# A change to a kernel

A Trainium2 kernel in Tile for eight cores. Each change is traced through the code before it is run; then its result is given, and at the end why.

## The inputs

From the reference program:

~~~python
kernel_name = 'mk_perceiver_d1_seqx_r2_4b3488'
~~~

The reference program's inputs, by name, type and shape, before any split over the cores:

~~~text
x: bfloat16 [32, 64, 512]
ctx_1024: bfloat16 [32, 1601, 512]
L0_xattn_w_sim: bfloat16 [1536]
L0_xattn_b_sim: bfloat16 [1]
L0_xattn_W_qv: bfloat16 [2048, 512]
L0_xattn_b_qv: bfloat16 [512]
L0_attn_Wq: bfloat16 [512, 512]
L0_attn_bq: bfloat16 [512]
L0_attn_Wk: bfloat16 [512, 512]
L0_attn_bk: bfloat16 [512]
L0_attn_Wv: bfloat16 [512, 512]
L0_attn_bv: bfloat16 [512]
L0_attn_Wm: bfloat16 [512, 512]
L0_attn_bm: bfloat16 [512]
L0_ffn_w_router: bfloat16 [8, 512]
L0_ffn_w1_stack: bfloat16 [8, 512, 512]
L0_ffn_w2_stack: bfloat16 [8, 512, 512]
L0_ffn_ws1: bfloat16 [1024, 512]
L0_ffn_ws2: bfloat16 [512, 1024]
~~~

## The kernel

This version passes the check below. Lines that stand in the diff are not repeated here, as marked.

~~~python
from contextlib import ExitStack
from concourse import mybir
import concourse.bass as bass
from concourse.masks import make_identity
BF = mybir.dt.bfloat16
F32 = mybir.dt.float32
A = mybir.AluOpType
AF = mybir.ActivationFunctionType
AX = mybir.AxisListType
G8 = [list(range(8))]
C8 = ("core_a", "core_b", "hbm")
def input_shard_spec():
    return {
        "x": (C8, None, None),
        "ctx_1024": (C8, None, None),
        "L0_ffn_w1_stack": (C8, None, None),
        "L0_ffn_w2_stack": (C8, None, None),
        "L0_ffn_ws1": (C8, None),
        "L0_ffn_ws2": (None, C8),
    }
class K:
    def b1(k, shape):
        return k.wk.tile(shape, BF, name="b1k", bufs=6)
    def b2(k, shape):
        return k.wk.tile(shape, BF, name="b2k", bufs=3)
def allgather(tc, every, mine):
    with tc.collective(replica_groups=G8, shared_outs=[every], sems=1) as cc:
        (recv,) = cc.sems
        inc = cc.remote_dma_broadcast_einops(every, mine, remote_sem=recv, repeat="R p f -> S p R f")
        cc.wait_inc(recv, inc, acquire=[every])
def ln_stats(nc, k, src):
    st = k.wk.tile([128, 6], F32, name="ln_st", bufs=2)
    mv = k.wk.tile([128, 2], F32, name="ln_mv", bufs=2)
    rs = k.wk.tile([128, 1], F32, name="ln_rs", bufs=2)
    nc.vector.bn_stats(out=st[:], in_=src)
    nc.vector.bn_aggr(out=mv[:], in_=st[:])
    nc.scalar.activation(rs[:], mv[:, 1:2], AF.Ln, bias=k.eps[:])
    nc.scalar.activation(rs[:], rs[:], AF.Exp, scale=-0.5)
    return mv, rs
def layernorm(nc, k, src, dst):
    mv, rs = ln_stats(nc, k, src)
    nc.vector.tensor_scalar(out=dst, in0=src, scalar1=mv[:, 0:1], scalar2=rs[:], op0=A.subtract, op1=A.mult)
    return mv, rs
def transpose4(nc, k, src, dst, eng):
    tp = k.ps.tile([128, 8, 128], BF, name="tp", bufs=2)
    for d in range(4):
        nc.tensor.transpose(tp[:, d, :], src[:, d * 128:(d + 1) * 128], k.idb[:])
    if eng == "v":
        nc.vector.tensor_copy(out=dst, in_=tp[:, 0:4, :])
    else:
        nc.scalar.copy(out=dst, in_=tp[:, 0:4, :])
def bank(k, i, dt=F32):
# ... lines 53 to 296 stand in the diff
    g = k.wk.tile([128, 8], F32, name="gg", bufs=2)
    gs = k.wk.tile([128, 1], F32, name="gs", bufs=2)
# ... lines 299 to 314 stand in the diff
                lhsT = k.rs[:, e * 4 + fb, cb * 128:cb * 128 + 128]
            else:
                lhsT = k.r1[:, e, cb * 512 + fb * 128:cb * 512 + fb * 128 + 128]
            nc.tensor.matmul(p[:, fb * 128:fb * 128 + 128], lhsT, s.hT[:, cb, :], start=(cb == 0), stop=(cb == 3))
    r = k.b1([128, 4, 128])
    nc.scalar.activation(r[:], p[:].rearrange("p (f t) -> p f t", f=4), AF.Relu)
    if kind == "s":
        u = k.ar.tile([128, 4, 128], BF, name="us%d%d" % (P, e), offset=O_US + (P * 2 + e) * 1024)
        nc.vector.tensor_tensor(out=u[:], in0=r[:], in1=r[:], op=A.mult)
    else:
        v = k.b1([128, 4, 128])
        nc.vector.tensor_tensor(out=v[:], in0=r[:], in1=s.G[:, e, :].unsqueeze(1).to_broadcast([128, 4, 128]), op=A.mult)
        u = k.ar.tile([128, 4, 128], BF, name="u%d%d" % (P, e), offset=O_U + (P * 8 + e) * 1024)
        nc.vector.tensor_tensor(out=u[:], in0=r[:], in1=v[:], op=A.mult)
    return u
def mm2_rhs(k, kind, e, fb, lo, hi):
    if kind == "s":
        return k.rs[:, e * 4 + fb, 512 + lo:512 + hi]
    return k.r2[:, e, fb * 512 + lo:fb * 512 + hi]
def emit_out(tc, nc, k, P, o, lo, hi):
    n = hi - lo
    s = k.st[P]
    ob = k.wk.tile([128, n], BF, name="o%d%d" % (P, lo))
    nc.vector.tensor_tensor(out=ob[:], in0=o, in1=s.x2[:, lo:hi], op=A.add)
    every = k.ar.tile([128, 8, n], BF, name="ev%d%d" % (P, lo), offset=O_WA + P * 8192 + lo * 16)
    allgather(tc, every[:], ob[:])
    for b in range(2):
        nc.sync.dma_start(out=k.out[:, :, :].rearrange("(r q b) i d -> q b i r d", q=2, b=2)[P, b][:, :, lo:hi], in_=every[64 * b:64 * b + 64])
O_C = (0, 13312, 26624, 39936)
O_CT = (53248, 66560, 79872, 53248)
O_OWN = 79872
O_WQV = 93184
O_WA = 109568
O_RS = 0
O_R2 = 16384
# ... lines 350 to 355 stand in the diff
    k.out = outs[0]
    with ExitStack() as es:
        wk = k.wk = es.enter_context(tc.tile_pool(name="wk", bufs=1))
        ar = k.ar = es.enter_context(tc.tile_pool(name="ar", bufs=1))
        k.ps = es.enter_context(tc.tile_pool(name="ps", bufs=1, space=bass.MemoryType.PSUM))
# ... lines 361 to 368 stand in the diff
        nc.vector.memset(k.eps[:], 1e-5)
        k.idf = wk.tile([128, 128], F32, name="idf")
        nc.gpsimd.tensor_copy(out=k.idf[:], in_=k.idb[:])
        k.onf = wk.tile([128, 128], F32, name="onf")
# ... lines 373 to 382 stand in the diff
            src = ins["ctx_1024"][b, 0:1536, :].rearrange("(p n) d -> p n d", p=128)
            if ha:
                nc.gpsimd.memset(c[64:128, 12, :], 0.0)
                nc.sync.dma_start(out=c[:, 6:12, :], in_=src[:, 6:12, :])
# ... lines 387 to 418 stand in the diff
        k.mask = wk.tile([128, 256], BF, name="mask")
        nc.gpsimd.memset(k.mask[:], 0.0)
# ... lines 421 to 478 stand in the diff
~~~

## The check

Each version is built for the chip and then run in the instruction-level simulator with its race detector on. The run must end, and the outputs must be finite and agree with the reference within bounds. A version can fail by a data race, a semaphore race, a deadlock, NaN or inf, wrong values, a read of memory that it has not written, or a refusal by the build. The simulator fills memory that was never written with NaN and refuses most reads of bytes that still belong to an earlier tile. Tile gives a tile its slot at its first write; tiles of one tag take their slots in the order in which the code first writes them, while other ready work may be reordered; a deadlock over slots is found when the kernel is built. The race detector takes semaphore waits and drains, with what follows from them, as order. Queue order serves between TensorE's matmuls and transposes, except in the row-tile case below; on another engine it does not order a compute instruction's write after an earlier compute instruction's read, whatever the distance. It also counts as data races, when nothing orders them, two engines on one PSUM bank and 32-partition quadrant, reads included; two matmuls from different row tiles of one tiling mode into one bank and quadrant; and two Pool instructions in which different Q7 cores both read or both write the same 16 partitions, the cores being counted from each operand's start partition. A wait on an engine's compute instruction covers its earlier compute instructions. Most reads of SBUF or PSUM bytes last written under another tensor's name are refused, padding included.

## Change 1, to the kernel above

~~~diff
--- before.py
+++ after.py
@@ -53,244 +53,276 @@
     return k.ps.tile([128, 512], F32, name="s%d" % i, bufs=1)
 def acc(k):
     return k.ps.tile([128, 512], F32, name="acc", bufs=2)
-def own_weights(nc, k, own, send):
-    jobs = []
-    for cb in range(4):
-        jobs.append((own[:, 4096 + cb * 128: 4096 + cb * 128 + 128], cb * 128))
-    for cb in range(4):
-        jobs.append((own[:, 4608 + cb * 128: 4608 + cb * 128 + 128], 512 + cb * 128))
-    for cb in range(4):
-        for fb in range(4):
-            jobs.append((own[:, fb * 512 + cb * 128: fb * 512 + cb * 128 + 128], 1024 + cb * 512 + fb * 128))
-    for fb in range(4):
-        for db in range(4):
-            jobs.append((own[:, 2048 + db * 512 + fb * 128: 2048 + db * 512 + fb * 128 + 128], 3072 + fb * 512 + db * 128))
-    for g in range(5):
-        tp = k.ps.tile([128, 8, 128], BF, name="tp", bufs=2)
-        for j in range(8):
-            nc.tensor.transpose(tp[:, j, :], jobs[g * 8 + j][0], k.idb[:])
-        d0 = jobs[g * 8][1]
-        nc.scalar.copy(out=send[:, d0:d0 + 1024].rearrange("p (a b) -> p a b", a=8), in_=tp[:])
-def stage1_pre(nc, k, P):
+OWN_JOBS = (
+    [(4096 + cb * 128, cb * 128) for cb in range(4)]
+    + [(4608 + cb * 128, 512 + cb * 128) for cb in range(4)]
+    + [(fb * 512 + cb * 128, 1024 + cb * 512 + fb * 128) for cb in range(4) for fb in range(4)]
+    + [(2048 + db * 512 + fb * 128, 3072 + fb * 512 + db * 128) for fb in range(4) for db in range(4)]
+)
+def own_group(nc, k, g):
+    tp = k.ps.tile([128, 8, 128], BF, name="tp", bufs=2)
+    for j in range(8):
+        o, _ = OWN_JOBS[g * 8 + j]
+        nc.tensor.transpose(tp[:, j, :], k.own[:, o:o + 128], k.idb[:])
+    d0 = OWN_JOBS[g * 8][1]
+    nc.scalar.copy(out=k.send[:, d0:d0 + 1024].rearrange("p (a b) -> p a b", a=8), in_=tp[:])
+def s1_ln(nc, k, P):
     s = k.st[P]
     s.h = k.wk.tile([128, 512], BF, name="h", bufs=2)
     s.mv, s.rs = layernorm(nc, k, k.x[:, P, :], s.h[:])
-    h3 = k.b1([128, 512])
-    nc.vector.tensor_tensor(out=h3[:], in0=s.h[:], in1=k.wsim[:, 1024:1536], op=A.mult)
-    nc.vector.tensor_tensor(out=h3[:], in0=h3[:], in1=k.wsim[:, 512:1024], op=A.add)
+def s1_xT(nc, k, P):
+    s = k.st[P]
+    s.xT = k.b1([128, 4, 128])
+    transpose4(nc, k, k.x[:, P, :], s.xT[:], "s")
+def s1_hT(nc, k, P):
+    s = k.st[P]
+    s.ft = k.wk.tile([128, 16, 128], BF, name="ft", bufs=2)
+    transpose4(nc, k, s.h, s.ft[:, 0:4, :], "s")
+def s1_h3(nc, k, P):
+    s = k.st[P]
+    s.h3 = k.b1([128, 512])
+    nc.vector.tensor_tensor(out=s.h3[:], in0=s.h[:], in1=k.wsim[:, 1024:1536], op=A.mult)
+    nc.vector.tensor_tensor(out=s.h3[:], in0=s.h3[:], in1=k.wsim[:, 512:1024], op=A.add)
+def s1_c1(nc, k, P):
+    s = k.st[P]
     s.c1 = k.wk.tile([128, 1], F32, name="c1", bufs=2)
     junk = k.b1([128, 512])
     nc.vector.scalar_tensor_tensor(out=junk[:], in0=s.h[:], scalar=1.0, in1=k.wsim[:, 0:512], op0=A.mult, op1=A.mult, accum_out=s.c1[:])
+def s1_w3(nc, k, P):
+    s = k.st[P]
     s.w3 = k.wk.tile([128, 16, 128], BF, name="w3", bufs=2)
     for q in range(2):
         tp = k.ps.tile([128, 8, 128], BF, name="tp", bufs=2)
         for j in range(8):
             kk = q * 8 + j
-            src = h3[:, (kk // 2) * 64:(kk // 2) * 64 + 64].rearrange("p (d two) -> p two d", two=2)[:, kk % 2, :]
+            src = s.h3[:, (kk // 2) * 64:(kk // 2) * 64 + 64].rearrange("p (d two) -> p two d", two=2)[:, kk % 2, :]
             for J in range(4):
                 nc.tensor.transpose(tp[32 * J:32 * J + 32, j, :], src, k.idb[:], tile_position=(0, 32 * J))
-        if q:
-            nc.vector.tensor_copy(out=s.w3[:, 8:16, :], in_=tp[:])
-        else:
-            nc.scalar.copy(out=s.w3[:, 0:8, :], in_=tp[:])
-    s.ft = k.wk.tile([128, 16, 128], BF, name="ft", bufs=2)
-    transpose4(nc, k, s.h, s.ft[:, 0:4, :], "v")
-def stage1_x(nc, k, P):
-    s = k.st[P]
-    xT = k.b1([128, 4, 128])
-    transpose4(nc, k, k.x[:, P, :], xT[:], "s")
-    if P == 0:
-        cs = acc(k)
-        for f in range(4):
-            nc.tensor.matmul(cs[:], k.onb[:], k.wqv[:, f, :], start=(f == 0), stop=(f == 3))
-        k.cs = k.wk.tile([128, 512], F32, name="cs")
-        nc.scalar.copy(out=k.cs[:], in_=cs[:])
+        nc.scalar.copy(out=s.w3[:, q * 8:q * 8 + 8, :], in_=tp[:])
+def s1_cs(nc, k):
+    cs = acc(k)
+    for f in range(4):
+        nc.tensor.matmul(cs[:], k.onb[:], k.wqv[:, f, :], start=(f == 0), stop=(f == 3))
+    k.cs = k.wk.tile([128, 512], F32, name="cs")
+    nc.scalar.copy(out=k.cs[:], in_=cs[:])
+def s1_zx(nc, k, P):
+    s = k.st[P]
     zx = acc(k)
     for f in range(4):
-        nc.tensor.matmul(zx[:], xT[:, f, :], k.wqv[:, f, :], start=(f == 0), stop=(f == 3))
+        nc.tensor.matmul(zx[:], s.xT[:, f, :], k.wqv[:, f, :], start=(f == 0), stop=(f == 3))
     s.xb = k.wk.tile([128, 512], F32, name="xb", bufs=2)
-    nc.vector.tensor_tensor(out=s.xb[:], in0=k.x[:, P, :], in1=k.bqv[:], op=A.add)
+    nc.gpsimd.tensor_tensor(out=s.xb[:], in0=k.x[:, P, :], in1=k.bqv[:], op=A.add)
     nm = k.wk.tile([128, 1], F32, name="nm", bufs=2)
     nc.vector.tensor_scalar(out=nm[:], in0=s.mv[:, 0:1], scalar1=s.rs[:], scalar2=-1.0, op0=A.mult, op1=A.mult)
     nc.vector.scalar_tensor_tensor(out=s.xb[:], in0=zx[:], scalar=s.rs[:], in1=s.xb[:], op0=A.mult, op1=A.add)
     nc.vector.scalar_tensor_tensor(out=s.xb[:], in0=k.cs[:], scalar=nm[:], in1=s.xb[:], op0=A.mult, op1=A.add)
 JN = (416, 416, 385, 384)
 NR = ((0, 6), (6, 13))
-def ctx_transpose(nc, k, b, ha):
+def s1_ct(nc, k, b, ha):
     lo, hi = NR[ha]
     nc.vector.transpose(out=k.ct[b][:, lo:hi, :].rearrange("p a b -> p (a b)").bitcast(F32), in_=k.c[b][:, lo:hi, :].rearrange("p a b -> p (a b)").bitcast(F32))
-def stage1(nc, k, P):
-    s = k.st[P]
-    cs = [k.c[2 * P], k.c[2 * P + 1]]
+def s1_S(nc, k, P, ha):
+    s = k.st[P]
     cts = [k.ct[2 * P], k.ct[2 * P + 1]]
-    S = [bank(k, J) for J in range(4)]
-    for ha in range(2):
-        lo = NR[ha][0]
-        for b in range(2):
-            ctx_transpose(nc, k, 2 * P + b, ha)
-        for kk in range(16):
-            for J in range(4):
-                hi = NR[ha][1] - (1 if ha and J == 3 else 0)
-                for b in range(2):
-                    mv = cts[b][32 * J:32 * J + 32, lo:hi, :].rearrange("p n (d j two) -> p n d j two", d=8, two=2)[:, :, kk // 2, :, kk % 2]
-                    nc.tensor.matmul(S[J][64 * b:64 * b + 64, lo * 32:hi * 32], s.w3[32 * J:32 * J + 32, kk, 64 * b:64 * b + 64], mv,
-                                     start=(kk == 0), stop=(kk == 15), tile_position=(32 * J, 64 * b))
+    if ha == 0:
+        s.S = [bank(k, J) for J in range(4)]
+    lo = NR[ha][0]
+    for kk in range(16):
+        for J in range(4):
+            hi = NR[ha][1] - (1 if ha and J == 3 else 0)
+            for b in range(2):
+                mv = cts[b][32 * J:32 * J + 32, lo:hi, :].rearrange("p n (d j two) -> p n d j two", d=8, two=2)[:, :, kk // 2, :, kk % 2]
+                nc.tensor.matmul(s.S[J][64 * b:64 * b + 64, lo * 32:hi * 32], s.w3[32 * J:32 * J + 32, kk, 64 * b:64 * b + 64], mv,
+                                 start=(kk == 0), stop=(kk == 15), tile_position=(32 * J, 64 * b))
+def s1_max(nc, k, P):
+    s = k.st[P]
     m4 = k.wk.tile([128, 4], F32, name="m4", bufs=2)
     for J in range(4):
-        nc.vector.tensor_reduce(out=m4[:, J:J + 1], in_=S[J][:, 0:JN[J]], axis=AX.X, op=A.max)
-    mx = k.wk.tile([128, 2], F32, name="mx", bufs=2)
-    nc.vector.tensor_reduce(out=mx[:, 0:1], in_=m4[:], axis=AX.X, op=A.max)
-    nc.vector.tensor_scalar(out=mx[:, 1:2], in0=mx[:, 0:1], scalar1=-1.0, scalar2=None, op0=A.mult)
-    Pm = k.wk.tile([128, 13, 4, 32], BF, name="Pm", bufs=1)
-    s4 = k.wk.tile([128, 4], F32, name="s4", bufs=2)
+        nc.vector.tensor_reduce(out=m4[:, J:J + 1], in_=s.S[J][:, 0:JN[J]], axis=AX.X, op=A.max)
+    s.mx = k.wk.tile([128, 2], F32, name="mx", bufs=2)
+    nc.vector.tensor_reduce(out=s.mx[:, 0:1], in_=m4[:], axis=AX.X, op=A.max)
+    nc.vector.tensor_scalar(out=s.mx[:, 1:2], in0=s.mx[:, 0:1], scalar1=-1.0, scalar2=None, op0=A.mult)
+def s1_exp(nc, k, P):
+    s = k.st[P]
+    s.Pm = k.wk.tile([128, 13, 4, 32], BF, name="Pm", bufs=1)
+    s.s5 = k.wk.tile([128, 5], F32, name="s5", bufs=2)
     for J in range(4):
-        n = JN[J] // 32
-        if J == 2:
-            nc.scalar.activation(Pm[:, 0:12, J, :], S[J][:, 0:384].rearrange("p (n j) -> p n j", j=32), AF.Exp, bias=mx[:, 1:2], accum_out=s4[:, J:J + 1])
-            e1 = k.wk.tile([128, 1], F32, name="e1", bufs=2)
-            nc.scalar.activation(e1[:], S[J][:, 384:385], AF.Exp, bias=mx[:, 1:2])
-            nc.vector.tensor_copy(out=Pm[:, 12, 2, 0:1], in_=e1[:])
-        else:
-            nc.scalar.activation(Pm[:, 0:n, J, :], S[J][:, 0:n * 32].rearrange("p (n j) -> p n j", j=32), AF.Exp, bias=mx[:, 1:2], accum_out=s4[:, J:J + 1])
+        n = (13, 13, 12, 12)[J]
+        nc.scalar.activation(s.Pm[:, 0:n, J, :], s.S[J][:, 0:n * 32].rearrange("p (n j) -> p n j", j=32), AF.Exp, bias=s.mx[:, 1:2], accum_out=s.s5[:, J:J + 1])
+    nc.scalar.activation(s.s5[:, 4:5], s.S[2][:, 384:385], AF.Exp, bias=s.mx[:, 1:2])
+def s1_pn(nc, k, P):
+    s = k.st[P]
+    nc.vector.tensor_copy(out=s.Pm[:, 12, 2, 0:1], in_=s.s5[:, 4:5])
     sm = k.wk.tile([128, 1], F32, name="sm", bufs=2)
-    nc.vector.tensor_reduce(out=sm[:], in_=s4[:], axis=AX.X, op=A.add)
-    nc.vector.tensor_tensor(out=sm[:], in0=sm[:], in1=e1[:], op=A.add)
+    nc.vector.tensor_reduce(out=sm[:], in_=s.s5[:], axis=AX.X, op=A.add)
     nc.vector.reciprocal(out=sm[:], in_=sm[:])
-    Pf = Pm[:].rearrange("p n j i -> p (n j i)")
-    nc.vector.tensor_scalar(out=Pf[:, 0:1601], in0=Pf[:, 0:1601], scalar1=sm[:], scalar2=None, op0=A.mult)
-    PT = k.wk.tile([128, 13, 128], BF, name="PT", bufs=1)
+    s.Pf = s.Pm[:].rearrange("p n j i -> p (n j i)")
+    nc.vector.tensor_scalar(out=s.Pf[:, 0:1601], in0=s.Pf[:, 0:1601], scalar1=sm[:], scalar2=None, op0=A.mult)
+def s1_PT(nc, k, P):
+    s = k.st[P]
+    s.PT = k.wk.tile([128, 13, 128], BF, name="PT", bufs=1)
     tp = k.ps.tile([128, 8, 128], BF, name="tp", bufs=2)
     for n in range(8):
-        nc.tensor.transpose(tp[:, n, :], Pf[:, n * 128:n * 128 + 128], k.idb[:])
-    nc.vector.tensor_copy(out=PT[:, 0:8, :], in_=tp[:])
+        nc.tensor.transpose(tp[:, n, :], s.Pf[:, n * 128:n * 128 + 128], k.idb[:])
+    nc.vector.tensor_copy(out=s.PT[:, 0:8, :], in_=tp[:])
     tp = k.ps.tile([128, 8, 128], BF, name="tp", bufs=2)
     for n in range(8, 12):
-        nc.tensor.transpose(tp[:, n - 8, :], Pf[:, n * 128:n * 128 + 128], k.idb[:])
-    nc.tensor.transpose(tp[0:65, 4, :], Pf[:, 1536:1601], k.idb[:])
-    nc.scalar.copy(out=PT[:, 8:12, :], in_=tp[:, 0:4, :])
-    nc.scalar.copy(out=PT[0:65, 12, :], in_=tp[0:65, 4, :])
+        nc.tensor.transpose(tp[:, n - 8, :], s.Pf[:, n * 128:n * 128 + 128], k.idb[:])
+    nc.tensor.transpose(tp[0:65, 4, :], s.Pf[:, 1536:1601], k.idb[:])
+    nc.scalar.copy(out=s.PT[:, 8:12, :], in_=tp[:, 0:4, :])
+    nc.scalar.copy(out=s.PT[0:65, 12, :], in_=tp[0:65, 4, :])
+def s1_hq(nc, k, P):
+    s = k.st[P]
+    cs = [k.c[2 * P], k.c[2 * P + 1]]
     hq = acc(k)
     for d in range(4):
         for b in range(2):
             for n in range(13):
                 kp = 128 if n < 12 else 65
-                nc.tensor.matmul(hq[:, d * 128 + b * 64:d * 128 + b * 64 + 64], cs[b][0:kp, n, d * 128:d * 128 + 128], PT[0:kp, n, b * 64:b * 64 + 64],
+                nc.tensor.matmul(hq[:, d * 128 + b * 64:d * 128 + b * 64 + 64], cs[b][0:kp, n, d * 128:d * 128 + 128], s.PT[0:kp, n, b * 64:b * 64 + 64],
                                  start=(n == 0), stop=(n == 12))
     nc.scalar.copy(out=s.ft[:, 4:8, :], in_=hq[:].rearrange("p (d t) -> p d t", d=4))
     nc.vector.tensor_tensor(out=s.ft[:, 8:12, :], in0=s.ft[:, 0:4, :], in1=s.ft[:, 4:8, :], op=A.mult)
-    L = k.wk.tile([128, 1], F32, name="L", bufs=2)
-    nc.vector.tensor_tensor(out=L[:], in0=mx[:, 0:1], in1=s.c1[:], op=A.add)
+def s1_b1(nc, k, P):
+    s = k.st[P]
+    s.L = k.wk.tile([128, 1], F32, name="L", bufs=2)
+    nc.vector.tensor_tensor(out=s.L[:], in0=s.mx[:, 0:1], in1=s.c1[:], op=A.add)
     dg = k.wk.tile([128, 128], F32, name="dg", bufs=2)
-    nc.vector.tensor_scalar(out=dg[:], in0=k.idf[:], scalar1=L[:], scalar2=None, op0=A.mult)
+    nc.vector.tensor_scalar(out=dg[:], in0=k.idf[:], scalar1=s.L[:], scalar2=None, op0=A.mult)
     lb = acc(k)
     nc.tensor.matmul(lb[:, 0:128], k.onf[:], dg[:], start=True, stop=True)
     bm = k.wk.tile([128, 2], F32, name="bmx", bufs=2)
-    nc.vector.tensor_reduce(out=bm[:], in_=lb[:, 0:128].rearrange("p (b i) -> p b i", b=2), axis=AX.X, op=A.max)
-    nc.vector.tensor_scalar(out=bm[:], in0=bm[:], scalar1=-1.0, scalar2=None, op0=A.mult)
-    Be = k.wk.tile([128, 2], BF, name="Be", bufs=2)
-    nc.vector.memset(Be[:], 0.0)
-    nc.scalar.activation(Be[0:64, 0:1], L[0:64, :], AF.Exp, bias=bm[0:64, 0:1])
-    nc.scalar.activation(Be[64:128, 1:2], L[64:128, :], AF.Exp, bias=bm[64:128, 1:2])
+    nc.vector.tensor_reduce(out=bm[:], in_=lb[:, 0:128].rearrange("p (b i) -> p b i", b=2), axis=AX.X, op=A.max, negate=True)
+    s.Be = k.wk.tile([128, 2], BF, name="Be", bufs=2)
+    nc.vector.memset(s.Be[:], 0.0)
+    nc.scalar.activation(s.Be[0:64, 0:1], s.L[0:64, :], AF.Exp, bias=bm[0:64, 0:1])
+    nc.scalar.activation(s.Be[64:128, 1:2], s.L[64:128, :], AF.Exp, bias=bm[64:128, 1:2])
+def s1_b2(nc, k, P):
+    s = k.st[P]
     hc = acc(k)
     for d in range(4):
-        nc.tensor.matmul(hc[:, d * 2:d * 2 + 2], s.h[:, d * 128:d * 128 + 128], Be[:], start=True, stop=True)
-    nc.tensor.matmul(hc[:, 8:10], k.onb[:], Be[:], start=True, stop=True)
+        nc.tensor.matmul(hc[:, d * 2:d * 2 + 2], s.h[:, d * 128:d * 128 + 128], s.Be[:], start=True, stop=True)
+    nc.tensor.matmul(hc[:, 8:10], k.onb[:], s.Be[:], start=True, stop=True)
     rb = k.wk.tile([128, 2], F32, name="rb", bufs=2)
     nc.vector.reciprocal(out=rb[:], in_=hc[:, 8:10])
     hcs = k.wk.tile([128, 4, 2], F32, name="hcs", bufs=2)
     nc.vector.tensor_tensor(out=hcs[:], in0=hc[:, 0:8].rearrange("p (d b) -> p d b", b=2), in1=rb[:].unsqueeze(1).to_broadcast([128, 4, 2]), op=A.mult)
     nc.vector.tensor_tensor(out=s.ft[:, 12:16, :].rearrange("p d (b i) -> p d b i", b=2), in0=s.ft[:, 0:4, :].rearrange("p d (b i) -> p d b i", b=2),
                             in1=hcs[:].unsqueeze(3).to_broadcast([128, 4, 2, 64]), op=A.mult)
+def s1_z(nc, k, P):
+    s = k.st[P]
     z = acc(k)
     for n, f in enumerate([12, 13, 14, 15, 4, 5, 6, 7, 8, 9, 10, 11]):
         nc.tensor.matmul(z[:], s.ft[:, f, :], k.wqv[:, f, :], start=(n == 0), stop=(n == 11))
     s.x1 = s.xb
     nc.vector.tensor_tensor(out=s.x1[:], in0=z[:], in1=s.xb[:], op=A.add)
-def stage2(nc, k, P):
-    s = k.st[P]
-    h = k.b1([128, 512])
-    layernorm(nc, k, s.x1[:], h[:])
+def s2_ln(nc, k, P):
+    s = k.st[P]
+    s.h2 = k.b1([128, 512])
+    layernorm(nc, k, s.x1[:], s.h2[:])
+def s2_hT(nc, k, P):
+    s = k.st[P]
+    s.h2T = k.b1([128, 4, 128])
+    transpose4(nc, k, s.h2, s.h2T[:], "s")
     s.x1b = s.x1
     nc.vector.tensor_tensor(out=s.x1b[:], in0=s.x1[:], in1=k.bm[:], op=A.add)
-    hT = k.b1([128, 4, 128])
-    transpose4(nc, k, h, hT[:], "s")
-    qkT = k.b2([128, 2, 4, 128])
+def s2_qk(nc, k, P):
+    s = k.st[P]
+    s.qkT = k.b2([128, 2, 4, 128])
     for w in range(2):
         q = acc(k)
         for ob in range(4):
             for cb in range(4):
-                nc.tensor.matmul(q[:, ob * 128:ob * 128 + 128], k.wa[:, w, cb, ob * 128:ob * 128 + 128], hT[:, cb, :], start=(cb == 0), stop=(cb == 3))
-        nc.vector.tensor_tensor(out=qkT[:, w], in0=q[:].rearrange("p (o t) -> p o t", o=4), in1=k.bT[:, w * 4:w * 4 + 4].unsqueeze(2).to_broadcast([128, 4, 128]), op=A.add)
+                nc.tensor.matmul(q[:, ob * 128:ob * 128 + 128], k.wa[:, w, cb, ob * 128:ob * 128 + 128], s.h2T[:, cb, :], start=(cb == 0), stop=(cb == 3))
+        nc.vector.tensor_tensor(out=s.qkT[:, w], in0=q[:].rearrange("p (o t) -> p o t", o=4), in1=k.bT[:, w * 4:w * 4 + 4].unsqueeze(2).to_broadcast([128, 4, 128]), op=A.add)
+def s2_v(nc, k, P):
+    s = k.st[P]
     v = acc(k)
     for b in range(2):
         for cb in range(4):
             for h2 in range(2):
-                nc.tensor.matmul(v[64 * h2:64 * h2 + 64, b * 256:b * 256 + 256], hT[:, cb, b * 64:b * 64 + 64],
+                nc.tensor.matmul(v[64 * h2:64 * h2 + 64, b * 256:b * 256 + 256], s.h2T[:, cb, b * 64:b * 64 + 64],
                                  k.wa[:, 2, cb, :].rearrange("p (hp two d) -> p hp two d", two=2, d=32)[:, :, h2, :],
                                  start=(cb == 0), stop=(cb == 3), tile_position=(0, 64 * h2))
-    V = k.wk.tile([128, 2, 8, 33], BF, name="V", bufs=2)
-    nc.vector.memset(V[:, :, :, 32:33], 1.0)
-    nc.vector.tensor_tensor(out=V[:, :, :, 0:32], in0=v[:].rearrange("p (b h d) -> p b h d", b=2, h=8), in1=k.bvp[:].unsqueeze(1).to_broadcast([128, 2, 8, 32]), op=A.add)
-    S = [bank(k, g) for g in range(4)]
+    s.V = k.wk.tile([128, 2, 8, 33], BF, name="V", bufs=2)
+    nc.vector.memset(s.V[:, :, :, 32:33], 1.0)
+    nc.vector.tensor_tensor(out=s.V[:, :, :, 0:32], in0=v[:].rearrange("p (b h d) -> p b h d", b=2, h=8), in1=k.bvp[:].unsqueeze(1).to_broadcast([128, 2, 8, 32]), op=A.add)
+def s2_sc(nc, k, P):
+    s = k.st[P]
+    S = s.S2 = [bank(k, g) for g in range(4)]
     for g in range(4):
         nc.tensor.matmul(S[g][:, 0:256], k.idb[:], k.mask[:], start=True, stop=False)
     for ob in range(4):
         for g in range(4):
             for b in range(2):
-                nc.tensor.matmul(S[g][64 * b:64 * b + 64, ob * 64:ob * 64 + 64], qkT[32 * g:32 * g + 32, 0, ob, b * 64:b * 64 + 64],
-                                 qkT[32 * g:32 * g + 32, 1, ob, b * 64:b * 64 + 64], start=False, stop=(ob == 3), tile_position=(32 * g, 64 * b))
+                nc.tensor.matmul(S[g][64 * b:64 * b + 64, ob * 64:ob * 64 + 64], s.qkT[32 * g:32 * g + 32, 0, ob, b * 64:b * 64 + 64],
+                                 s.qkT[32 * g:32 * g + 32, 1, ob, b * 64:b * 64 + 64], start=False, stop=(ob == 3), tile_position=(32 * g, 64 * b))
+def s2_sm(nc, k, P):
+    s = k.st[P]
     m = k.wk.tile([128, 4, 4], F32, name="am", bufs=2)
-    Pb = k.b2([128, 4, 4, 64])
+    s.Pb = k.b2([128, 4, 4, 64])
     for g in range(4):
-        sg = S[g][:, 0:256].rearrange("p (o t) -> p o t", o=4)
+        sg = s.S2[g][:, 0:256].rearrange("p (o t) -> p o t", o=4)
         nc.vector.tensor_reduce(out=m[:, g, :], in_=sg, axis=AX.X, op=A.max)
         sc = k.wk.tile([128, 4, 64], F32, name="sc", bufs=2)
         nc.vector.tensor_tensor(out=sc[:], in0=sg, in1=m[:, g, :].unsqueeze(2).to_broadcast([128, 4, 64]), op=A.subtract)
-        nc.scalar.activation(Pb[:, :, g, :], sc[:], AF.Exp, scale=32.0 ** -0.5)
+        nc.scalar.activation(s.Pb[:, :, g, :], sc[:], AF.Exp, scale=32.0 ** -0.5)
+def s2_PT(nc, k, P):
+    s = k.st[P]
     tp = k.ps.tile([128, 8, 128], BF, name="tp", bufs=2)
-    Pf = Pb[:].rearrange("p o g t -> p (o g t)")
+    Pf = s.Pb[:].rearrange("p o g t -> p (o g t)")
     for hp in range(8):
         nc.tensor.transpose(tp[:, hp, :], Pf[:, hp * 128:hp * 128 + 128], k.idb[:])
-    PT = k.b2([128, 8, 128])
-    nc.scalar.copy(out=PT[:], in_=tp[:])
+    s.aPT = k.b2([128, 8, 128])
+    nc.vector.tensor_copy(out=s.aPT[:], in_=tp[:])
+def s2_pv(nc, k, P):
+    s = k.st[P]
     av = [bank(k, h2) for h2 in range(2)]
     for hp in range(8):
         for b in range(2):
             for h2 in range(2):
-                nc.tensor.matmul(av[h2][64 * b:64 * b + 64, hp * 33:hp * 33 + 33], PT[64 * h2:64 * h2 + 64, hp, b * 64:b * 64 + 64], V[64 * h2:64 * h2 + 64, b, hp, :],
+                nc.tensor.matmul(av[h2][64 * b:64 * b + 64, hp * 33:hp * 33 + 33], s.aPT[64 * h2:64 * h2 + 64, hp, b * 64:b * 64 + 64], s.V[64 * h2:64 * h2 + 64, b, hp, :],
                                  start=True, stop=True, tile_position=(64 * h2, 64 * b))
-    at = k.b1([128, 8, 2, 32])
+    s.at = k.b1([128, 8, 2, 32])
     ri = k.wk.tile([128, 2, 8, 1], F32, name="ri", bufs=2)
     for h2 in range(2):
         a3 = av[h2][:, 0:264].rearrange("p (h d) -> p h d", d=33)
         nc.vector.reciprocal(out=ri[:, h2], in_=a3[:, :, 32:33])
-        nc.vector.tensor_tensor(out=at[:, :, h2, :], in0=a3[:, :, 0:32], in1=ri[:, h2].to_broadcast([128, 8, 32]), op=A.mult)
-    atT = k.b1([128, 4, 128])
-    transpose4(nc, k, at[:].rearrange("p a b c -> p (a b c)"), atT[:], "s")
+        nc.vector.tensor_tensor(out=s.at[:, :, h2, :], in0=a3[:, :, 0:32], in1=ri[:, h2].to_broadcast([128, 8, 32]), op=A.mult)
+def s2_at(nc, k, P):
+    s = k.st[P]
+    s.atT = k.b1([128, 4, 128])
+    transpose4(nc, k, s.at[:].rearrange("p a b c -> p (a b c)"), s.atT[:], "s")
+def s2_o(nc, k, P):
+    s = k.st[P]
     z = acc(k)
     for cb in range(4):
-        nc.tensor.matmul(z[:], atT[:, cb, :], k.wa[:, 3, cb, :], start=(cb == 0), stop=(cb == 3))
+        nc.tensor.matmul(z[:], s.atT[:, cb, :], k.wa[:, 3, cb, :], start=(cb == 0), stop=(cb == 3))
     s.x2 = s.x1b
     nc.vector.tensor_tensor(out=s.x2[:], in0=z[:], in1=s.x1b[:], op=A.add)
-def stage3_pre(nc, k, P):
-    s = k.st[P]
-    h = k.wk.tile([128, 512], F32, name="hf", bufs=1)
-    layernorm(nc, k, s.x2[:], h[:])
+def s3_ln(nc, k, P):
+    s = k.st[P]
+    s.hf = k.wk.tile([128, 512], F32, name="hf", bufs=1)
+    layernorm(nc, k, s.x2[:], s.hf[:])
+def s3_T(nc, k, P):
+    s = k.st[P]
     tp = acc(k)
     for cb in range(4):
-        nc.tensor.transpose(tp[:, cb * 128:cb * 128 + 128], h[:, cb * 128:cb * 128 + 128], k.idf[:])
+        nc.tensor.transpose(tp[:, cb * 128:cb * 128 + 128], s.hf[:, cb * 128:cb * 128 + 128], k.idf[:])
     s.hT = k.wk.tile([128, 4, 128], BF, name="h3T", bufs=2)
     nc.scalar.copy(out=s.hT[:], in_=tp[:].rearrange("p (c t) -> p c t", c=4))
-    hTf = k.wk.tile([128, 4, 128], F32, name="hTf", bufs=1)
-    nc.vector.tensor_copy(out=hTf[:], in_=tp[:].rearrange("p (c t) -> p c t", c=4))
+    s.hTf = k.wk.tile([128, 4, 128], F32, name="hTf", bufs=1)
+    nc.vector.tensor_copy(out=s.hTf[:], in_=tp[:].rearrange("p (c t) -> p c t", c=4))
+def s3_r(nc, k, P):
+    s = k.st[P]
     lg = acc(k)
     for cb in range(4):
-        nc.tensor.matmul(lg[:, 0:8], hTf[:, cb, :], k.wrT[:, cb, :], start=(cb == 0), stop=(cb == 3))
+        nc.tensor.matmul(lg[:, 0:8], s.hTf[:, cb, :], k.wrT[:, cb, :], start=(cb == 0), stop=(cb == 3))
     l = k.wk.tile([128, 8], F32, name="lgs", bufs=2)
     nc.vector.tensor_copy(out=l[:], in_=lg[:, 0:8])
     m8 = k.wk.tile([128, 8], F32, name="m8", bufs=2)
     nc.vector.max(out=m8[:], in_=l[:])
-    nm = k.wk.tile([128, 1], F32, name="nm", bufs=2)
+    nm = k.wk.tile([128, 1], F32, name="gnm", bufs=2)
     nc.vector.tensor_scalar(out=nm[:], in0=m8[:, 0:1], scalar1=-1.0, scalar2=None, op0=A.mult)
     e = k.wk.tile([128, 8], F32, name="ge", bufs=2)
     nc.scalar.activation(e[:], l[:], AF.Exp, bias=nm[:])
@@ -299,16 +331,18 @@
     nc.vector.scalar_tensor_tensor(out=g[:], in0=l[:], scalar=m8[:, 1:2], in1=e[:], op0=A.is_ge, op1=A.mult, accum_out=gs[:])
     nc.vector.reciprocal(out=gs[:], in_=gs[:])
     nc.vector.tensor_scalar(out=g[:], in0=g[:], scalar1=gs[:], scalar2=None, op0=A.mult)
-    D = k.b2([128, 8, 128])
-    nc.vector.tensor_tensor(out=D[:], in0=k.idb[:].unsqueeze(1).to_broadcast([128, 8, 128]), in1=g[:].unsqueeze(2).to_broadcast([128, 8, 128]), op=A.mult)
+    s.D = k.b2([128, 8, 128])
+    nc.vector.tensor_tensor(out=s.D[:], in0=k.idb[:].unsqueeze(1).to_broadcast([128, 8, 128]), in1=g[:].unsqueeze(2).to_broadcast([128, 8, 128]), op=A.mult)
+def s3_g(nc, k, P):
+    s = k.st[P]
     s.G = k.wk.tile([128, 8, 128], BF, name="G", bufs=2)
     for q in range(2):
         gb = bank(k, 2 + q)
-        nc.tensor.matmul(gb[:], k.onb[:], D[:, 4 * q:4 * q + 4, :].rearrange("p e t -> p (e t)"), start=True, stop=True)
+        nc.tensor.matmul(gb[:], k.onb[:], s.D[:, 4 * q:4 * q + 4, :].rearrange("p e t -> p (e t)"), start=True, stop=True)
         nc.scalar.copy(out=s.G[:, 4 * q:4 * q + 4, :], in_=gb[:].rearrange("p (e t) -> p e t", e=4))
 def mm1(nc, k, P, kind, e, b):
     s = k.st[P]
-    p = bank(k, b)
+    p = acc(k) if b < 0 else bank(k, b)
     for fb in range(4):
         for cb in range(4):
             if kind == "s":
@@ -350,6 +384,134 @@
 O_R1 = 53248
 O_U = O_WQV
 O_US = 49152
+def mm2(nc, k, dst, items, n0, lo, hi):
+    n = n0
+    for kind, e, u in items:
+        for fb in range(4):
+            nc.tensor.matmul(dst, u[:, fb, :], mm2_rhs(k, kind, e, fb, lo, hi), start=(n == 0), stop=(n == 39))
+            n += 1
+def small_T(nc, k, small, small2):
+    k.bT = k.wk.tile([128, 8], BF, name="bT")
+    tp = k.ps.tile([128, 8, 128], BF, name="tp", bufs=2)
+    nc.tensor.transpose(tp[:, 4, 0:8], small2[:], k.idb[0:8, 0:8])
+    for cb in range(4):
+        nc.tensor.transpose(tp[:, cb, 0:8], small[0:8, cb * 128:cb * 128 + 128], k.idb[0:8, 0:8])
+    nc.vector.tensor_copy(out=k.bT[:], in_=tp[:, 4, 0:8])
+    k.wrT = k.wk.tile([128, 4, 8], F32, name="wrT")
+    nc.vector.tensor_copy(out=k.wrT[:], in_=tp[:, 0:4, 0:8])
+def schedule(tc, nc, k, small, small2):
+    def do(f, *a):
+        f(nc, k, *a)
+    do(s1_ln, 0)
+    do(s1_ln, 1)
+    do(s1_xT, 0)
+    do(s1_hT, 0)
+    do(s1_xT, 1)
+    do(s1_hT, 1)
+    do(s1_ct, 0, 0)
+    do(s1_h3, 0)
+    do(s1_w3, 0)
+    do(s1_h3, 1)
+    do(s1_w3, 1)
+    do(s1_ct, 1, 0)
+    do(s1_c1, 0)
+    do(s1_c1, 1)
+    do(s1_ct, 0, 1)
+    do(s1_S, 0, 0)
+    do(s1_ct, 1, 1)
+    do(s1_S, 0, 1)
+    do(s1_ct, 2, 0)
+    do(s1_max, 0)
+    do(s1_exp, 0)
+    do(s1_ct, 3, 0)
+    do(s1_pn, 0)
+    do(s1_S, 1, 0)
+    do(s1_PT, 0)
+    do(s1_ct, 2, 1)
+    do(s1_ct, 3, 1)
+    do(s1_b1, 0)
+    do(s1_hq, 0)
+    do(s1_b2, 0)
+    do(s1_S, 1, 1)
+    own = k.own = k.ar.tile([128, 5120], BF, name="own", offset=O_OWN)
+    nc.sync.dma_start(out=own[:, 4096:4608], in_=k.ins["L0_ffn_ws1"][:, :])
+    nc.sync.dma_start(out=own[:, 4608:5120].rearrange("p (a c) -> p a c", a=4), in_=k.ins["L0_ffn_ws2"][:, :].rearrange("(a p) c -> p a c", p=128))
+    nc.sync.dma_start(out=own[:, 0:2048].rearrange("p (a c) -> p a c", a=4), in_=k.ins["L0_ffn_w1_stack"][0, :, :].rearrange("(a p) c -> p a c", p=128))
+    nc.sync.dma_start(out=own[:, 2048:4096].rearrange("p (a c) -> p a c", a=4), in_=k.ins["L0_ffn_w2_stack"][0, :, :].rearrange("(a p) c -> p a c", p=128))
+    k.load_wa(3)
+    do(s1_cs)
+    do(s1_zx, 0)
+    do(s1_zx, 1)
+    do(s1_max, 1)
+    do(s1_exp, 1)
+    do(s1_z, 0)
+    do(s1_pn, 1)
+    do(s1_PT, 1)
+    do(s2_ln, 0)
+    do(s1_b1, 1)
+    do(s1_hq, 1)
+    do(s1_b2, 1)
+    do(s2_hT, 0)
+    do(small_T, small, small2)
+    do(s2_qk, 0)
+    do(s1_z, 1)
+    do(s2_v, 0)
+    do(s2_sc, 0)
+    do(s2_ln, 1)
+    do(own_group, 0)
+    k.rs = k.ar.tile([128, 8, 1024], BF, name="rs", offset=O_RS)
+    allgather(tc, k.rs[:], k.send[:, 0:1024])
+    do(s2_hT, 1)
+    do(s2_sm, 0)
+    do(s2_qk, 1)
+    do(s2_v, 1)
+    for g in range(1, 5):
+        do(own_group, g)
+    k.r1 = k.ar.tile([128, 8, 2048], BF, name="r1", offset=O_R1)
+    k.r2 = k.ar.tile([128, 8, 2048], BF, name="r2", offset=O_R2)
+    with tc.collective(replica_groups=G8, shared_outs=[k.r1[:], k.r2[:]], sems=2) as cc:
+        sa, sb = cc.sems
+        i1 = cc.remote_dma_broadcast_einops(k.r1[:], k.send[:, 1024:3072], remote_sem=sa, repeat="R p f -> S p R f")
+        i2 = cc.remote_dma_broadcast_einops(k.r2[:], k.send[:, 3072:5120], remote_sem=sb, repeat="R p f -> S p R f")
+        cc.wait_inc(sa, i1, acquire=[k.r1[:]])
+        cc.wait_inc(sb, i2, acquire=[k.r2[:]])
+    do(s2_PT, 0)
+    do(s2_pv, 0)
+    do(s2_sc, 1)
+    do(s2_at, 0)
+    do(s2_o, 0)
+    do(s2_sm, 1)
+    do(s3_ln, 0)
+    do(s2_PT, 1)
+    do(s3_T, 0)
+    do(s2_pv, 1)
+    us = [[], []]
+    do(s2_at, 1)
+    us[0].append(("s", 0, mm1(nc, k, 0, "s", 0, -1)))
+    do(s2_o, 1)
+    us[0].append(("s", 1, mm1(nc, k, 0, "s", 1, 3)))
+    do(s3_ln, 1)
+    do(s3_r, 0)
+    do(s3_T, 1)
+    do(s3_g, 0)
+    us[1].append(("s", 0, mm1(nc, k, 1, "s", 0, 0)))
+    do(s3_r, 1)
+    us[1].append(("s", 1, mm1(nc, k, 1, "s", 1, 1)))
+    do(s3_g, 1)
+    o = acc(k)
+    mm2(nc, k, o[:], us[0], 0, 0, 512)
+    oh = [acc(k), bank(k, 3)]
+    for q in range(2):
+        mm2(nc, k, oh[q][:, 0:256], us[1], 0, q * 256, q * 256 + 256)
+    for e in range(8):
+        us[0].append(("e", e, mm1(nc, k, 0, "e", e, e % 3)))
+    mm2(nc, k, o[:], us[0][2:], 8, 0, 512)
+    emit_out(tc, nc, k, 0, o[:], 0, 512)
+    for e in range(8):
+        us[1].append(("e", e, mm1(nc, k, 1, "e", e, e % 3)))
+    for q in range(2):
+        mm2(nc, k, oh[q][:, 0:256], us[1][2:], 8, q * 256, q * 256 + 256)
+        emit_out(tc, nc, k, 1, oh[q][:, 0:256], q * 256, q * 256 + 256)
 def kernel(tc, ins, outs):
     nc = tc.nc
     k = K()
@@ -361,8 +523,6 @@
         nc.scalar.preload_act_table_set("natural_log_exp_and_others")
         k.x = wk.tile([128, 2, 512], BF, name="x")
         nc.sync.dma_start(out=k.x[:], in_=ins["x"][:, :, :].rearrange("(P b) i d -> (b i) P d", P=2))
-        k.wsim = wk.tile([128, 1536], BF, name="wsim")
-        nc.scalar.dma_start(out=k.wsim[:], in_=ins["L0_xattn_w_sim"][:].partition_broadcast(128))
         k.idb = wk.tile([128, 128], BF, name="idb")
         make_identity(nc, k.idb[:])
         k.eps = wk.tile([128, 1], F32, name="eps")
@@ -373,10 +533,10 @@
         nc.gpsimd.memset(k.onf[:], 1.0)
         k.onb = wk.tile([128, 128], BF, name="onb")
         nc.gpsimd.memset(k.onb[:], 1.0)
-        send = wk.tile([128, 5120], BF, name="send")
+        send = k.send = wk.tile([128, 5120], BF, name="send")
         k.st = [K(), K()]
         k.c = [ar.tile([128, 13, 512], BF, name="c%d" % b, offset=O_C[b]) for b in range(4)]
-        k.ct = [ar.tile([128, 13, 512], BF, name="ct%d" % b, offset=O_CT[b]) for b in range(3)]
+        k.ct = [ar.tile([128, 13, 512], BF, name="ct%d" % b, offset=O_CT[b]) for b in range(4)]
         def load_ctx(b, ha):
             c = k.c[b]
             lo, hi = NR[ha]
@@ -387,32 +547,37 @@
                 nc.sync.dma_start(out=c[0:65, 12, :], in_=ins["ctx_1024"][b, 1536:1601, :])
             else:
                 nc.sync.dma_start(out=c[:, 0:6, :], in_=src[:, 0:6, :])
+        load_ctx(0, 0)
+        k.wsim = wk.tile([128, 1536], BF, name="wsim")
+        nc.sync.dma_start(out=k.wsim[:], in_=ins["L0_xattn_w_sim"][:].partition_broadcast(128))
+        load_ctx(1, 0)
+        load_ctx(0, 1)
+        load_ctx(1, 1)
         for ha in range(2):
-            for b in range(2):
+            for b in range(2, 4):
                 load_ctx(b, ha)
-        own = ar.tile([128, 5120], BF, name="own", offset=O_OWN)
-        nc.sync.dma_start(out=own[:, 4096:4608], in_=ins["L0_ffn_ws1"][:, :])
-        nc.sync.dma_start(out=own[:, 4608:5120].rearrange("p (a c) -> p a c", a=4), in_=ins["L0_ffn_ws2"][:, :].rearrange("(a p) c -> p a c", p=128))
-        nc.sync.dma_start(out=own[:, 0:2048].rearrange("p (a c) -> p a c", a=4), in_=ins["L0_ffn_w1_stack"][0, :, :].rearrange("(a p) c -> p a c", p=128))
-        nc.sync.dma_start(out=own[:, 2048:4096].rearrange("p (a c) -> p a c", a=4), in_=ins["L0_ffn_w2_stack"][0, :, :].rearrange("(a p) c -> p a c", p=128))
         k.wqv = ar.tile([128, 16, 512], BF, name="wqv", offset=O_WQV)
         wq_src = ins["L0_xattn_W_qv"][:, :].rearrange("(f p) d -> p f d", p=128)
         nc.sync.dma_start(out=k.wqv[:, 0:4], in_=wq_src[:, 0:4])
+        k.bqv = wk.tile([128, 512], BF, name="bqv")
+        nc.sync.dma_start(out=k.bqv[:], in_=ins["L0_xattn_b_qv"][:].partition_broadcast(128))
         nc.sync.dma_start(out=k.wqv[:, 4:16], in_=wq_src[:, 4:16])
-        k.bqv = wk.tile([128, 512], BF, name="bqv")
-        nc.scalar.dma_start(out=k.bqv[:], in_=ins["L0_xattn_b_qv"][:].partition_broadcast(128))
-        for b in range(2, 4):
-            for ha in range(2):
-                load_ctx(b, ha)
         small = wk.tile([8, 512], BF, name="small")
-        nc.scalar.dma_start(out=small[0:8, :], in_=ins["L0_ffn_w_router"][:, :])
         small2 = wk.tile([8, 128], BF, name="small2")
-        nc.scalar.dma_start(out=small2[0:4, :], in_=ins["L0_attn_bq"][:].rearrange("(o p) -> o p", o=4))
-        nc.scalar.dma_start(out=small2[4:8, :], in_=ins["L0_attn_bk"][:].rearrange("(o p) -> o p", o=4))
+        nc.sync.dma_start(out=small[0:8, :], in_=ins["L0_ffn_w_router"][:, :])
+        nc.sync.dma_start(out=small2[0:4, :], in_=ins["L0_attn_bq"][:].rearrange("(o p) -> o p", o=4))
+        nc.sync.dma_start(out=small2[4:8, :], in_=ins["L0_attn_bk"][:].rearrange("(o p) -> o p", o=4))
+        k.wa = ar.tile([128, 4, 4, 512], BF, name="wa", offset=O_WA)
+        def load_wa(w):
+            nm = ["L0_attn_Wq", "L0_attn_Wk", "L0_attn_Wv", "L0_attn_Wm"][w]
+            nc.sync.dma_start(out=k.wa[:, w], in_=ins[nm][:, :].rearrange("(c p) o -> p c o", p=128))
+        k.load_wa, k.ins = load_wa, ins
+        for w in range(3):
+            load_wa(w)
         bvb = wk.tile([128, 8, 2, 32], BF, name="bvb")
-        nc.scalar.dma_start(out=bvb[:].rearrange("p a b c -> p (a b c)"), in_=ins["L0_attn_bv"][:].partition_broadcast(128))
+        nc.sync.dma_start(out=bvb[:].rearrange("p a b c -> p (a b c)"), in_=ins["L0_attn_bv"][:].partition_broadcast(128))
         k.bm = wk.tile([128, 512], BF, name="bm")
-        nc.scalar.dma_start(out=k.bm[:], in_=ins["L0_attn_bm"][:].partition_broadcast(128))
+        nc.sync.dma_start(out=k.bm[:], in_=ins["L0_attn_bm"][:].partition_broadcast(128))
         k.bvp = wk.tile([128, 8, 32], BF, name="bvp")
         nc.gpsimd.tensor_copy(out=k.bvp[0:64], in_=bvb[0:64, :, 0, :])
         nc.gpsimd.tensor_copy(out=k.bvp[64:128], in_=bvb[64:128, :, 1, :])
@@ -421,58 +586,6 @@
         for b in range(2):
             m = k.mask[64 * b:64 * b + 64, :].rearrange("p (o t) -> p o t", o=4)
             nc.gpsimd.affine_select(out=m, in_=m, compare_op=A.is_ge, fill=-1e12, base=0, pattern=[[0, 4], [-1, 64]], channel_multiplier=1)
-        k.wa = ar.tile([128, 4, 4, 512], BF, name="wa", offset=O_WA)
-        for w, nm in enumerate(["L0_attn_Wq", "L0_attn_Wk", "L0_attn_Wv", "L0_attn_Wm"]):
-            nc.sync.dma_start(out=k.wa[:, w], in_=ins[nm][:, :].rearrange("(c p) o -> p c o", p=128))
-        stage1_pre(nc, k, 0)
-        stage1_pre(nc, k, 1)
-        own_weights(nc, k, own, send)
-        stage1_x(nc, k, 0)
-        stage1_x(nc, k, 1)
-        stage1(nc, k, 0)
-        k.rs = ar.tile([128, 8, 1024], BF, name="rs", offset=O_RS)
-        allgather(tc, k.rs[:], send[:, 0:1024])
-        k.ct.append(ar.tile([128, 13, 512], BF, name="ct3", offset=O_CT[3]))
-        stage1(nc, k, 1)
-        k.r1 = ar.tile([128, 8, 2048], BF, name="r1", offset=O_R1)
-        k.r2 = ar.tile([128, 8, 2048], BF, name="r2", offset=O_R2)
-        with tc.collective(replica_groups=G8, shared_outs=[k.r1[:], k.r2[:]], sems=2) as cc:
-            sa, sb = cc.sems
-            i1 = cc.remote_dma_broadcast_einops(k.r1[:], send[:, 1024:3072], remote_sem=sa, repeat="R p f -> S p R f")
-            i2 = cc.remote_dma_broadcast_einops(k.r2[:], send[:, 3072:5120], remote_sem=sb, repeat="R p f -> S p R f")
-            cc.wait_inc(sa, i1, acquire=[k.r1[:]])
-            cc.wait_inc(sb, i2, acquire=[k.r2[:]])
-        k.bT = wk.tile([128, 8], BF, name="bT")
-        tp = k.ps.tile([128, 8, 128], BF, name="tp", bufs=2)
-        nc.tensor.transpose(tp[:, 4, 0:8], small2[:], k.idb[0:8, 0:8])
-        for cb in range(4):
-            nc.tensor.transpose(tp[:, cb, 0:8], small[0:8, cb * 128:cb * 128 + 128], k.idb[0:8, 0:8])
-        nc.vector.tensor_copy(out=k.bT[:], in_=tp[:, 4, 0:8])
-        k.wrT = wk.tile([128, 4, 8], F32, name="wrT")
-        nc.vector.tensor_copy(out=k.wrT[:], in_=tp[:, 0:4, 0:8])
-        for P in range(2):
-            stage2(nc, k, P)
-        for P in range(2):
-            stage3_pre(nc, k, P)
-        us = [[], []]
-        o = [acc(k)]
-        def mm2(dst, P, n0, items, lo, hi):
-            n = n0
-            for kind, e, u in items:
-                for fb in range(4):
-                    nc.tensor.matmul(dst, u[:, fb, :], mm2_rhs(k, kind, e, fb, lo, hi), start=(n == 0), stop=(n == 39))
-                    n += 1
-        for P in range(2):
-            for e in range(2):
-                us[P].append(("s", e, mm1(nc, k, P, "s", e, e + 2 * P)))
-        mm2(o[0][:], 0, 0, us[0], 0, 512)
-        for e in range(8):
-            us[0].append(("e", e, mm1(nc, k, 0, "e", e, e % 4)))
-        mm2(o[0][:], 0, 8, us[0][2:], 0, 512)
-        emit_out(tc, nc, k, 0, o[0][:], 0, 512)
-        for e in range(8):
-            us[1].append(("e", e, mm1(nc, k, 1, "e", e, e % 4)))
-        oh = [bank(k, 0), bank(k, 1)]
-        for q in range(2):
-            mm2(oh[q][:, 0:256], 1, 0, us[1], q * 256, q * 256 + 256)
-            emit_out(tc, nc, k, 1, oh[q][:, 0:256], q * 256, q * 256 + 256)
+        ET = mybir.EngineType
+        with tc.manual_schedule(engines={ET.PE, ET.DVE, ET.Activation}):
+            schedule(tc, nc, k, small, small2)
~~~

### Trace

1. Hunks in order.
- `own_weights` becomes `OWN_JOBS` and `own_group(g)`, on `k.own`, `k.send` and tag `tp`.
- Stage 1 is split into `s1_*` pieces. `s4` and `e1` become `s5` [128,5], `negate=True` replaces a multiply, and `xb` starts on GpSimd.
- Stages 2 and 3 are split into `s2_*` and `s3_*`. Tag `gnm` replaces a second `nm`, and `mm1` takes `acc` when `b < 0`.
- New `mm2`, `small_T` and `schedule` are added.
- The kernel body creates `ct3` early, moves loads to the sync queue, moves `own` and `load_wa(3)` into `schedule`, and wraps it in `tc.manual_schedule` for PE, DVE and Activation.

2. With three engines fixed in code order, a cycle can appear if a tile's first write stands before the last access to the tile whose slot it needs. Each tag is run for this.
PSUM holds `tp` 2 + `s0`–`s3` 4 + `acc` 2 = 8 banks, which fits. `tp` is always filled and drained inside one function.

3. Banks `s0`–`s3`: `s1_S(0,0)` opens them, `s1_S(0,1)` finishes, and `s1_max(0)` and `s1_exp(0)` read them. `s1_pn` reads only `s.s5`. Then `s1_S(1,0)` takes them anew.
`s1_exp(1)` precedes `s2_sc(0)`, `s2_sm(0)` precedes `s2_pv(0)`, and its DVE reads precede `s2_sc(1)`. Next come `s2_sm(1)`, `s2_pv(1)`, then `mm1` bank 3, `s3_g(0)` on 2 and 3, `mm1` on 0 and 1, and `s3_g(1)` on 2 and 3. Every earlier reader is already issued.

4. Does `acc` run out? Up to `s3_r(1)` each acc tile is read in the function that fills it. Then `o = acc(k)` and `oh = [acc(k), bank(k, 3)]` hold two acc slots and bank 3. The expert `mm1` calls use `e % 3`, so banks 0, 1 and 2 only. No later `acc(k)` is called, so nothing waits for these held slots.

5. Do the split accumulations stay whole? `mm2(..., us[0], 0, ...)` issues n = 0..7, and `us[0][2:]` starts at 8 and runs 32 steps to 39, where `stop` is set. P = 1 is the same, per half. `first_mm` clears the whole 2 KiB bank on the quadrants written (the Trainium skill, "PSUM — Partial Sum Buffer"), but `o`, `oh[0]` and `oh[1]` own separate banks, so no other start reaches them while they are open.

6. `s1_S` for ha = 0 writes columns 0:192 for all 16 kk before ha = 1 writes from 192. The second start clears bits of a finished group, leaving its data. Bank J receives only row tile 32*J, so no two row tiles meet in one bank. `s2_pv` gives bank h2 only row tile 64*h2.

7. Tag `b1k`, six slots: xT0, xT1, h3_0, h3_1, junk0, junk1 fill it. The seventh is `h2` of P0 in `s2_ln(0)`, and `s1_zx(0)`, the reader of xT0, stands before it. Then h2T0, h2_1, h2T1, at0, atT0: at0 is the eleventh, long after the junk writes finish. at1 is the thirteenth, and h2_0 was read by `s2_hT(0)`. It closes.

8. Tag `b2k`, three slots: qkT0, Pb0, qkT1, then aPT0, which needs qkT0's slot after `s2_sc(0)`. Pb1 needs Pb0's slot, read in `s2_PT(0)`. aPT1 can take aPT0's, read in `s2_pv(0)`. D0 and D1 take slots whose readers precede.

9. Statistics kept across functions: `s.mv` and `s.rs` sit in two-slot tags. `s1_ln(0)` and `s1_ln(1)` fill them, and both `s1_zx` calls read them before `s2_ln(0)` takes the third.
Single-slot tags: `Pm` is read by `s1_PT(0)` before `s1_exp(1)`; `PT` by `s1_hq(0)` before `s1_PT(1)`; `hf` by `s3_T(0)` before `s3_ln(1)`; `hTf` by `s3_r(0)` before `s3_T(1)`.

10. Arena aliases: a c or ct tile is 13 * 512 * 2 = 13312 bytes. `ct3` shares 53248 with `ct0`; it is first written in `s1_ct(3,0)`, after `s1_S(0,1)`, ct0's last reader. The early `tile()` call does not matter, because the slot comes at the first write.
`own` at 79872..90112 lies in `ct2`; its DMAs stand after `s1_S(1,1)`. `rs` 0..16384 covers c0 and part of c1, last read in `s1_hq(0)`. `r1` 53248..86016 overlaps `own`, last read in `own_group` 4, which precedes it. `r2` 16384..49152 and `us` 49152..53248 follow `s1_hq(1)`. `u` over `wqv` follows `s1_z(1)`. `ev` over `wa` follows `s2_o(1)`.

11. Unwritten reads: `load_wa(3)` supplies `wa[:, 3]` before `s2_o`. `small_T` writes `bT` before `s2_qk(0)` and `wrT` before `s3_r(0)`.
`Pm` has n = 13, 13, 12, 12 blocks, plus element [12, 2, 0] = 1536 + 64 = 1600 from `s5[:, 4:5]`. The slice 0:1601 is therefore fully written. `s5` has its four accumulators and the single exponential all written before the five-column sum, which equals the old four plus `e1`.

12. New operands: `nc.gpsimd.tensor_tensor` reads `k.x` and `k.bqv` and writes `xb`, all SBUF, so GpSimd's lack of PSUM access does not bar it (the Trainium skill, "GPSIMD Engine Reference"). All start at partition 0, so each Q7 core keeps its own 16 partitions. The later DVE update is a tracked dependency through `xb`.
Does `negate=True` negate the result or the input? The removed line multiplied the maximum by -1; negating the result matches it. The Trainium skill does not say what the flag does, so a small doubt remains.

13. PSUM neighbours: `s3_T` lets ScalarE and VectorE read one acc tile. Colliding reads are an error (the Trainium skill, "PSUM — Partial Sum Buffer"), but both name one tensor, and Tile serializes two engines' accesses to one bank of a tensor. `s1_exp` needs `mx`, which follows all VectorE reads of S.

14. Moved DMAs: `own` on the sync queue waits for ct2's release, and ct2's source loads are earlier in code. `load_wa(3)` behind it is needed only by `s2_o`. The first allgather reads `send[:, 0:1024]`, filled by `own_group(0)`; later groups write 1024 onward. GpSimd's `xb` work precedes the collectives.
Space: `e1` leaves, `gnm` enters, and `s5` exceeds `s4` by 4 bytes, so growth is negligible.

15. Weighing: no tag needs a slot still in later use, no alias is overwritten early, and no read lacks a writer. The riskiest access is `own` over `ct2`, closed by its DMAs standing after `do(s1_S, 1, 1)`. What remains is the builder's handling of `manual_schedule` around the collectives, and the meaning of `negate`. The forecast is a pass.

Verdict before the run: it passes the check (chance of passing: 80 in 100).

### Result

The version passed the check.

## Why change 1 passed

A near version deadlocked:

~~~text
concourse.bass_interp.DeadlockException: Deadlock detected!
Tile rs_1445 (needed by I-1447, InstRemoteDMABroadcastHostgenTriggerAnt from kernel.py::27) is waiting for a slot of tag 'offset=0 bytes=16384 bufs=1 align_bytes=32' of pool 'ar' (bufs=1); live tiles on the bytes of that tag's free slots: c0_120, c1_121.
Tile ct2_126 (needed by I-643, InstStreamTranspose from kernel.py::123) is waiting for a slot of tag 'offset=79872 bytes=13312 bufs=1 align_bytes=32' of pool 'ar' (bufs=1); live tiles on the bytes of that tag's free slots: own_164.
If tiles on the same bytes must be live at the same time, give one of them other bytes, for example with offset= or a larger ring window.
[cut]
~~~

From that version to this one:

~~~diff
--- before.py
+++ after.py
@@ -434,4 +434,10 @@
     do(s1_b2, 0)
     do(s1_S, 1, 1)
+    own = k.own = k.ar.tile([128, 5120], BF, name="own", offset=O_OWN)
+    nc.sync.dma_start(out=own[:, 4096:4608], in_=k.ins["L0_ffn_ws1"][:, :])
+    nc.sync.dma_start(out=own[:, 4608:5120].rearrange("p (a c) -> p a c", a=4), in_=k.ins["L0_ffn_ws2"][:, :].rearrange("(a p) c -> p a c", p=128))
+    nc.sync.dma_start(out=own[:, 0:2048].rearrange("p (a c) -> p a c", a=4), in_=k.ins["L0_ffn_w1_stack"][0, :, :].rearrange("(a p) c -> p a c", p=128))
+    nc.sync.dma_start(out=own[:, 2048:4096].rearrange("p (a c) -> p a c", a=4), in_=k.ins["L0_ffn_w2_stack"][0, :, :].rearrange("(a p) c -> p a c", p=128))
+    k.load_wa(3)
     do(s1_cs)
     do(s1_zx, 0)
@@ -566,4 +572,5 @@
             nm = ["L0_attn_Wq", "L0_attn_Wk", "L0_attn_Wv", "L0_attn_Wm"][w]
             nc.sync.dma_start(out=k.wa[:, w], in_=ins[nm][:, :].rearrange("(c p) o -> p c o", p=128))
+        k.load_wa, k.ins = load_wa, ins
         for w in range(3):
             load_wa(w)
@@ -572,10 +579,4 @@
         k.bm = wk.tile([128, 512], BF, name="bm")
         nc.sync.dma_start(out=k.bm[:], in_=ins["L0_attn_bm"][:].partition_broadcast(128))
-        own = k.own = ar.tile([128, 5120], BF, name="own", offset=O_OWN)
-        nc.sync.dma_start(out=own[:, 4096:4608], in_=ins["L0_ffn_ws1"][:, :])
-        nc.sync.dma_start(out=own[:, 4608:5120].rearrange("p (a c) -> p a c", a=4), in_=ins["L0_ffn_ws2"][:, :].rearrange("(a p) c -> p a c", p=128))
-        nc.sync.dma_start(out=own[:, 0:2048].rearrange("p (a c) -> p a c", a=4), in_=ins["L0_ffn_w1_stack"][0, :, :].rearrange("(a p) c -> p a c", p=128))
-        nc.sync.dma_start(out=own[:, 2048:4096].rearrange("p (a c) -> p a c", a=4), in_=ins["L0_ffn_w2_stack"][0, :, :].rearrange("(a p) c -> p a c", p=128))
-        load_wa(3)
         k.bvp = wk.tile([128, 8, 32], BF, name="bvp")
         nc.gpsimd.tensor_copy(out=k.bvp[0:64], in_=bvb[0:64, :, 0, :])
~~~

The place most likely to break was the reuse of ct2's bytes by `own`. ct2 starts at 79872 and spans 13312 bytes; `own` is 5120 bf16 columns, 10240 bytes, at `O_OWN = 79872`. The two cannot be live together.

In the near version the `own` tile and its four loads stood with the other loads in the kernel body, before `schedule` ran. `own` was therefore first written before ct2. It lives until `own_group(4)` reads it, yet ct2 is first written in `do(s1_ct, 2, 0)`, which the code puts far ahead of every `own_group`. With PE, DVE and Activation held to code order, the transpose into ct2 waits for `own`, and the `own_group` transposes stand on TensorE behind the matmuls of `s1_S(1, 0)`, which read ct2. The message shows this: ct2_126, needed by the StreamTranspose I-643, waits on live own_164; rs waits on c0 and c1, a consequence, since their last reader `s1_hq(0)` stands behind the same matmuls.

Here the tile and its loads stand after `do(s1_S, 1, 1)`, ct2's last reader, so ct2 takes the bytes first and `own` follows. The rule, a slot is given at first write and kept until the last access, comes from the stated Tile rule and the message.

The trace in hindsight. The forecast was right. Step 10 decided it: "its DMAs stand after `s1_S(1,1)`", and step 15 named the same line as the riskiest access. Step 10's "`own` at 79872..90112 lies in `ct2`" recounts correctly, as do the `rs`, `r1`, `r2` and `us` ranges.

Step 11, "The slice 0:1601 is therefore fully written", has the right count (1536 + 64 + 1), and holds. Step 7, "at0 is the eleventh", recounts as eleventh, and at1 as thirteenth. Step 3's "`s1_pn` reads only `s.s5`" leaves out `Pm` and `sm`, but neither is in PSUM, so its point about the banks holds.

The pass settles step 15's doubt over `manual_schedule` for the simulator. It does not settle step 12's over `negate=True`: `s1_b2` divides by the sum of `Be`, so another shift in the exponent would cancel unless it overflowed. Neither was run on a chip. Step 12's reading of that flag rested on a guess.

To carry over. When engines are pinned to code order and two tiles share arena bytes through `offset=`, check that the first writes, load DMAs included, stand in the code in the order in which the tiles are to use the bytes, and that nothing the earlier tile's last use needs stands behind an instruction that waits for the later tile.
